# A change to a kernel

A Trainium2 kernel in raw Bass. Each change is traced through the code before it is run; then its result is given, and at the end why.

## The inputs

The reference program's inputs, by name, type and shape:

~~~text
r_user_rep: float32 [512, 512]
r_indices: int32 [512, 50]
L0_rec_item_embeddings: float32 [12500, 512]
L0_rec_W_fuse: float32 [1024, 512]
L0_rec_b_fuse: float32 [512]
L0_rec_W_proj: float32 [512, 12500]
L0_rec_b_proj: float32 [12500]
~~~

## The kernel

This version passes the check below. Parts that the changes do not touch are left out, as marked.

~~~python
from contextlib import ExitStack
import concourse.bass as bass
from concourse import mybir
P = 128
F32 = mybir.dt.float32
F32R = mybir.dt.float32r
I32 = mybir.dt.int32
ALU = mybir.AluOpType
ACT = mybir.ActivationFunctionType
AX_X = mybir.AxisListType.X
TILES = 4
HK = 4
CHUNK = 500
# ... lines 14 to 33 stand in the diff
def retrieval_scores(nc, user_t_in, indices, table, w_fuse, b_fuse, last_item, w_proj, b_proj, out):
    H, B = user_t_in.shape
    K = indices.shape[1] // TILES
    V = table.shape[0]
    CHUNKS = V // CHUNK
# ... lines 39 to 45 stand in the diff
    out_dram = out.rearrange("(t p) v -> t p v", p=P)
    out_pairs = out.rearrange("(q s p) v -> s p q v", q=2, s=2, p=P)
    with ExitStack() as ctx:
        def sb(name, shape, dt=F32):
            return ctx.enter_context(nc.sbuf_tensor(name, shape, dt))
        def sem(name):
            return ctx.enter_context(nc.semaphore(name))
        w_hi = sb("w_hi", [P, 2 * UNITS, 2, CHUNK], F32R)
# ... lines 54 to 64 left out
        out_sb = sb("out_sb", [P, OUT_SLOTS, CHUNK])
        key_left = sb("key_left", [P, 2, K])
        key_sorted = sb("key_sorted", [P, SORTED])
        mask = sb("mask", [P, TILES, SORTED])
        rows = sb("rows", [P, TILES, COLUMNS + 1], I32)
        lap_row = sb("lap_row", [P, TILES], I32)
        n_inner = sb("n_inner", [P, TILES])
        most = sb("most", [P, TILES])
        over = sb("over", [P, 2, TILES])
# ... lines 74 to 79 stand in the diff
            def fb(name, shape, dt=F32):
                return first.enter_context(nc.sbuf_tensor(name, shape, dt))
            w0_hi = fb("w0_hi", [P, HK, CHUNK], F32R)
            w0_lo = fb("w0_lo", [P, HK, CHUNK], F32R)
            ring = fb("ring", [P, RING, H])
# ... lines 85 to 87 left out
            wf_ret = fb("wf_ret", [P, HK, H])
            ret_t = fb("ret_t", [P, HK, P])
# ... lines 90 to 101 left out
        pair_out = [part_out[:, 0, :, :], part_out[:, 1, :, :], out_sb[:, 0:2, :]]
        pairs_ps = [ctx.enter_context(nc.psum_tensor(f"pair{i}", [P, 2, 512], F32)) for i in range(4)]
        banks = [pairs_ps[i // 2][:, i % 2, :] for i in range(8)]
        idx = out_sb[:, 0, 0:TILES * K].bitcast(I32)
        key = out_sb[:, 0, TILES * K:2 * TILES * K]
        flags = out_sb[:, 1, 0:TILES * K]
# ... lines 108 to 119 stand in the diff
        first_idx_landed = sem("first_idx_landed")
        idx_landed = sem("idx_landed")
        user_landed = [sem(f"user_landed{k}") for k in range(HK)]
# ... lines 123 to 130 left out
        bias_landed = [sem(f"bias_landed{s}") for s in range(BIAS_SLOTS)]
        out_stored = [sem(f"out_stored{s}") for s in range(OUT_SLOTS)]
        slot_landed = [sem(f"slot_landed{p}") for p in range(RING)]
# ... lines 134 to 139 stand in the diff
        ident_ready = sem("ident_ready")
        dve_step = sem("dve_step")
        rows_ready = sem("rows_ready")
        rest_ready = sem("rest_ready")
        counted = sem("counted")
        counts_moved = sem("counts_moved")
        laps_ready = sem("laps_ready")
        n_left_ready = sem("n_left_ready")
        mask_ready = sem("mask_ready")
        kept_ready = sem("kept_ready")
        added = sem("added")
        home_added = sem("home_added")
        last_added = sem("last_added")
        slot_summed = sem("slot_summed")
        user_fused = sem("user_fused")
        ret_turned = sem("ret_turned")
        ret_ready = sem("ret_ready")
        fused = sem("fused")
# ... lines 158 to 160 left out
        lo_ready = sem("lo_ready")
        projected = sem("projected")
        evacuated = sem("evacuated")
        first_evacuated = sem("first_evacuated")
# ... lines 165 to 181 left out
        sum_kept = sem("sum_kept")
        b_seeded = sem("b_seeded")
        c_seeded = sem("c_seeded")
# ... lines 185 to 193 stand in the diff
            return (w_hi, w_lo)[of][:, 2 * (c - 1) + k // 2, :, :]
        def chunk_rows(of, c, k):
            if c % RESIDENT == 0:
# ... lines 197 to 208 left out
            return {B11: b_block(i, 0, 0), B21: b_block(i, 1, 0), B22: b_block(i, 1, 1), T3: b_block(i, 0, 1),
                    T1: t_sums[:, 0, :, :], T2: t_sums[:, 1, :, :], T4: t_sums[:, 1, :, :]}[u]
        def units_made(i, u):
# ... lines 212 to 225 stand in the diff
            return wide_ps[(TURN_EVERY * t + c) % 3]
        def group_of(t, c):
            return TILES * c + t if c >= RESIDENT else RESIDENT * t + c
        def wait_evacuated(engine, g):
            if g < RESIDENT:
                engine.wait_ge(first_evacuated, g + 1)
# ... lines 232 to 234 left out
        @block.sync
        def _(sp):
# ... lines 237 to 243 stand in the diff
                sp.dma_start(bias[:, c % BIAS_SLOTS:c % BIAS_SLOTS + 1, 0:CHUNK],
                             bp_dram[:, c * CHUNK:(c + 1) * CHUNK].unsqueeze(1).to_broadcast([P, 1, CHUNK]))\
                  .then_inc(bias_landed[c % BIAS_SLOTS], 16)
            def store(t, c):
                g = group_of(t, c)
                wait_evacuated(sp, g)
                sp.dma_start(out_dram[t, :, c * CHUNK:(c + 1) * CHUNK], out_sb[:, g % OUT_SLOTS, :])\
                  .then_inc(out_stored[g % OUT_SLOTS], 16)
            sp.dma_start(idx[:, 0:K], indices[:, 0:K]).then_inc(first_idx_landed, 16)
            for k in range(HK):
                sp.dma_start(wf_user[:, k, :], wf_dram[0, :, k, :]).then_inc(wf_user_landed[k], 16)
                if k == 0:
                    sp.dma_start(idx[:, K:TILES * K], indices[:, K:TILES * K]).then_inc(idx_landed, 16)
            sp.dma_start(last_rows[:], last_item.to_broadcast([P, H])).then_inc(last_landed, 16)
            load_chunk(0)
            sp.wait_ge(total_zeroed, 1)
            for row in (0, LO_ROW):
                sp.dma_start(bias_rows[row:row + RESIDENT, :],
                             b_proj[0:RESIDENT * CHUNK].rearrange("(c n) -> c n", n=CHUNK))\
# ... lines 263 to 281 stand in the diff
            def load_pair(i):
                for j in range(2):
                    for k in range(2):
                        load_block(i, k, j)
            def load_pair_bias(i):
                for j in range(2):
                    c = pair_chunk(i, j)
                    sp.dma_start(pair_bias[i % 2][j].unsqueeze(1),
                                 bp_dram[:, c * CHUNK:(c + 1) * CHUNK].unsqueeze(1).to_broadcast([P, 1, CHUNK]))\
                      .then_inc(pair_bias_landed[i % 2][j], 16)
            def store_pair(i, n):
# ... lines 293 to 295 left out
                sp.wait_ge(pair_evacuated, e + 1)
                sp.dma_start(out_pairs[half, :, :, c * CHUNK:(c + 1) * CHUNK], pair_out[e % OUT_SLOTS])\
                  .then_inc(pair_stored[e % OUT_SLOTS], 16)
            for c in range(RESIDENT):
# ... lines 300 to 302 left out
                if c == 1:
                    sp.wait_ge(lo_ready, 2 * RESIDENT)
# ... lines 305 to 308 left out
            sp.wait_ge(f_ready, HK * TILES)
# ... lines 310 to 312 left out
            for c in range(RESIDENT):
                store(3, c)
                if c == 1:
                    sp.wait_ge(lo_ready, 2 * (RESIDENT + 1))
# ... lines 317 to 320 left out
                if c == 4:
                    sp.wait_ge(s_lo_ready, 2)
# ... lines 323 to 332 left out
            for i in range(ROUNDS):
                if i + 2 < ROUNDS:
                    sp.wait_ge(unit_lo, units_made(i, B22))
# ... lines 336 to 344 left out
            for q in range(2):
                sp.wait_ge(last_evacuated, q + 1)
                c = CHUNKS - 1
                sp.dma_start(out_dram[2 * q, :, c * CHUNK:(c + 1) * CHUNK], pair_out[(4 * ROUNDS - 1) % OUT_SLOTS][:, q, :])\
                  .then_inc(last_stored, 16)
            for s in range(OUT_SLOTS):
                sp.wait_ge(out_stored[s], 16 * len(range(s, TILES * (RESIDENT + 1), OUT_SLOTS)))
                sp.wait_ge(pair_stored[s], 16 * len(range(s, 4 * ROUNDS - 1, OUT_SLOTS)))
            sp.wait_ge(last_stored, 32)
        @block.gpsimd
        def _(pool):
# ... lines 356 to 361 stand in the diff
            def gather(to, column, **how):
                return nc.gpsimd.indirect_dma_start(
# ... lines 364 to 374 stand in the diff
                elif j > last_add(u):
                    pool.wait_ge(ret_turned, u + 1)
                else:
                    pool.wait_ge(added, adds_done(u, j))
            def gather_home(t):
                if t:
                    pool.wait_ge(home_added, t)
                gather(home[:], rows[:, t, 0:1]).then_inc(home_landed[t], 16)
            def more_laps(t):
# ... lines 384 to 409 stand in the diff
                act.dma_start(user_t[:, k, :], user_dram[k]).then_inc(user_landed[k], 16)
            def split_hi(c, halves=(0, 1)):
                for h in halves:
                    act.wait_ge(w_landed[raw_of(c)][h], 16 * raw_uses(c))
                    if c >= RESIDENT and h == 0:
                        act.wait_ge(projected, group_of(TILES - 1, c - RESIDENT) + 1)
                    nc.scalar.copy(chunk_unit(0, c, 2 * h), raws[raw_of(c)][:, 2 * h:2 * h + 2, :])\
                      .then_inc(hi_ready, 1)
            def keep(i):
                nc.scalar.activation(kept[i], ident[:], ACT.Copy, scale=mask[:, 0, DVE_FIRST + i + 1:DVE_FIRST + i + 2])\
                  .then_inc(kept_ready, 1)
            def mean(t):
                act.wait_ge(ret_turned, t + 1)
                if t:
                    act.wait_ge(fused, HK * t)
                for k in range(HK):
                    nc.scalar.mul(ret_t[:, k, :], turn_bank(t)[:, k * P:(k + 1) * P], 1.0 / K).then_inc(ret_ready, 1)
            def fused_hi(t, parts=range(HK)):
                for n in parts:
                    act.wait_ge(fused, HK * t + n + 1)
                    nc.scalar.activation(f_hi[:, t, n, :], fused_ps[n][:, t * P:(t + 1) * P], ACT.Identity,
                                         bias=bf_col[:, n:n + 1]).then_inc(f_hi_ready, 1)
            def keep_last(j):
                act.wait_ge(mask_ready, 2)
                act.wait_ge(fused, HK)
                nc.scalar.activation(ret_t[:, j, :], ident[:], ACT.Copy,
                                     scale=mask[:, 1, last_add(1) + j + 2:last_add(1) + j + 3]).then_inc(kept_ready, 1)
            def evacuate_first(c):
# ... lines 438 to 440 left out
                nc.scalar.copy(out_sb[:, c % OUT_SLOTS, :], group_bank(0, c)[:, 0:CHUNK]).then_inc(first_evacuated, 1)
            def store_first(c):
                act.wait_ge(first_evacuated, c + 1)
# ... lines 444 to 449 left out
            nc.scalar.copy(bias_pick, ident[:, 0:RESIDENT]).then_inc(bias_hi_ready, 1)
            act.wait_ge(bias_hi_ready, 1)
            nc.scalar.copy(bias_pick[LO_ROW:LO_ROW + RESIDENT, :],
                           ident[LO_ROW:LO_ROW + RESIDENT, LO_ROW:LO_ROW + RESIDENT]).then_inc(bias_hi_ready, 1)
# ... lines 454 to 457 left out
            split_hi(2, (0,))
            mean(0)
            split_hi(2, (1,))
            split_hi(3, (0,))
            act.wait_ge(bf_landed, 16)
            fused_hi(0)
            split_hi(3, (1,))
            for c in range(RESIDENT):
# ... lines 466 to 480 stand in the diff
            def s_hi_of(q):
                act.wait_ge(s_summed, q + 1)
                nc.scalar.copy(s_hi[:, q, :, :, :].rearrange("p a k n -> p (a k n)"),
                               s_sum[:, :, :].rearrange("p a n -> p (a n)")).then_inc(s_hi_ready, 1)
            def unit_hi_of(i, u):
                if u in (B11, B21):
                    act.wait_ge(pair_landed[pair_raw(i, 0)][u == B21], 16 * pair_loads(i))
                elif u == B22:
# ... lines 489 to 559 left out
        def _(dve):
            steps = [0]
            def then(instruction):
                steps[0] += 1
                instruction.then_inc(dve_step, 1)
                dve.wait_ge(dve_step, steps[0])
            def keys(a, b):
                here, raw = key[:, a:b], idx[:, a:b]
# ... lines 568 to 575 stand in the diff
                    if t == 0:
                        nc.vector.tensor_scalar(rows[:, t, 8 * n:8 * n + 8], top, -1.0, None, ALU.mult)\
                          .then_inc(rows_ready, 1)
                    rest = key_left[:, n % 2, :]
                    then(nc.vector.match_replace(out=rest, in_to_replace=top, in_values=src, imm_value=-float(LAST)))
                    src = rest
                if t:
                    nc.vector.tensor_scalar(rows[:, t, 0:SORTED], key_sorted[:], -1.0, None, ALU.mult)\
# ... lines 584 to 591 stand in the diff
                dve.wait_ge(rows_ready, SORTED // 8 + t)
# ... lines 593 to 616 stand in the diff
                if t == 0 and i == 0:
                    nc.vector.tensor_scalar(total_ps[:], here, mask[:, 0, 1:2], None, ALU.mult).then_inc(added, 1)
# ... lines 619 to 625 stand in the diff
                if i == last_add(t):
                    dve.wait_ge(ret_turned, t)
                nc.vector.scalar_tensor_tensor(total[:] if i == last_add(t) else total_ps[:], here,
                                               mask[:, t, i + 1:i + 2], total_ps[:], ALU.mult, ALU.add).then_inc(added, 1)
            def add_last(t):
                share = n_left[:, t:t + 1]
                if t == 0:
                    dve.wait_ge(added, adds_done(0, DVE_FIRST - 1))
                    nc.vector.scalar_tensor_tensor(total_ps[:], last_rows[:], share, total_ps[:], ALU.mult, ALU.add)\
# ... lines 635 to 638 left out
                else:
                    dve.wait_ge(added, adds_done(t - 1, last_add(t - 1)))
                nc.vector.tensor_scalar(total_ps[:], last_rows[:], share, None, ALU.mult).then_inc(last_added, 1)
# ... lines 642 to 655 stand in the diff
            def split_lo(c, halves=(0, 1)):
                for h in halves:
                    dve.wait_ge(hi_ready, 2 * c + h + 1)
                    raw, hi, lo = raws[raw_of(c)], chunk_unit(0, c, 2 * h), chunk_unit(1, c, 2 * h)
                    step = 1 if c < RESIDENT else 2
                    for k in range(0, 2, step):
                        m = nc.vector.tensor_tensor(lo[:, k:k + step, :], raw[:, 2 * h + k:2 * h + k + step, :],
                                                    hi[:, k:k + step, :].bitcast(F32), ALU.subtract)
                    m.then_inc(lo_ready, 1)
# ... lines 665 to 669 left out
            def fused_lo(t, parts=range(HK)):
                for n in parts:
                    dve.wait_ge(f_hi_ready, HK * t + n + 1)
                    nc.vector.scalar_tensor_tensor(f_lo[:, t, n, :], fused_ps[n][:, t * P:(t + 1) * P],
                                                   bf_col[:, n:n + 1], f_hi[:, t, n, :].bitcast(F32),
                                                   ALU.add, ALU.subtract).then_inc(f_ready, 1)
            def evacuate(t, c):
# ... lines 677 to 680 left out
                if c < RESIDENT:
                    ps, row = group_bank(t, c), bias[:, c, 0:CHUNK]
                    if t == 1:
                        dve.wait_ge(bias_landed[c], 16)
                else:
                    ps, row = single_ps[t], one_bias[:, 0:CHUNK]
                    if t == 0:
                        dve.wait_ge(one_bias_landed, 16)
                nc.vector.tensor_tensor(out_sb[:, g % OUT_SLOTS, :], ps[:, 0:CHUNK], row, ALU.add).then_inc(evacuated, 1)
# ... lines 690 to 692 left out
            def s_sums(q):
# ... lines 694 to 698 left out
                nc.vector.tensor_tensor(f_sum[:, :, :].rearrange("p a n -> p (a n)"),
                                        f_hi[:, 2 * q:2 * q + 2, :, :].rearrange("p t k n -> p (t k n)").bitcast(F32),
                                        f_lo[:, 2 * q:2 * q + 2, :, :].rearrange("p t k n -> p (t k n)").bitcast(F32),
                                        ALU.add).then_inc(f_summed, 1)
                dve.wait_ge(f_summed, q + 1)
                nc.vector.tensor_tensor(s_sum[:, 0, :], f_of[1][0], f_of[1][1], ALU.add).then_inc(s_step, 1)
                nc.vector.tensor_tensor(s_sum[:, 2, :], f_of[0][0], f_of[1][0], ALU.subtract)
                dve.wait_ge(s_step, 2 * q + 1)
                nc.vector.tensor_tensor(s_sum[:, 1, :], s_sum[:, 0, :], f_of[0][0], ALU.subtract).then_inc(s_step, 1)
                dve.wait_ge(s_step, 2 * q + 2)
                nc.vector.tensor_tensor(s_sum[:, 3, :], f_of[0][1], s_sum[:, 1, :], ALU.subtract).then_inc(s_summed, 1)
            def s_lo_of(q):
                dve.wait_ge(s_hi_ready, q + 1)
                nc.vector.tensor_tensor(s_lo[:, q, :, :, :].rearrange("p a k n -> p (a k n)"),
                                        s_sum[:, :, :].rearrange("p a n -> p (a n)"),
                                        s_hi[:, q, :, :, :].rearrange("p a k n -> p (a k n)").bitcast(F32),
                                        ALU.subtract).then_inc(s_lo_ready, 1)
# ... lines 716 to 740 left out
            def evacuate_pair(i, n):
                e = 4 * i + n
                if n == 0:
                    dve.wait_ge(c_done, i + 1)
                    dve.wait_ge(sum_kept, 3 * i + 1)
                    ps, with_it = c_ps, kept_sums[0]
                elif n == 1:
                    dve.wait_ge(b_done, 2 * i + 1)
                    dve.wait_ge(sum_kept, 3 * i + 3)
                    ps, with_it = b_ps, kept_sums[0]
                elif n == 2:
                    dve.wait_ge(a_done, 4 * i + 4)
                    ps, with_it = a_ps[i % 2], pair_bias[i % 2][0].unsqueeze(1).to_broadcast([P, 2, CHUNK])
                else:
                    dve.wait_ge(b_done, 2 * i + 2)
                    ps, with_it = b_ps, kept_sums[1]
                if e >= OUT_SLOTS:
                    dve.wait_ge(pair_stored[e % OUT_SLOTS], 16 * (e // OUT_SLOTS))
                elif e == 2:
                    for s in range(2):
# ... lines 761 to 766 stand in the diff
            dve.wait_ge(idx_landed, 16)
# ... lines 768 to 815 stand in the diff
                        elif c == 1:
                            s_lo_of(0)
                            split_lo(RESIDENT, (0,))
                        elif c == 2:
                            split_lo(RESIDENT, (1,))
                            s_sums(1)
                        elif c == 3:
                            unit_lo_of(0, B11)
                            s_lo_of(1)
                        elif c == 5:
                            t_sum(0, 1)
                            t_sum(0, 2)
                        elif c == 6:
                            t_sum(0, 3)
                            unit_lo_of(0, T2)
                        elif c == 7:
                            t_sum(0, 4)
# ... lines 833 to 839 stand in the diff
            unit_lo_of(0, T3)
            for t in range(TILES):
# ... lines 842 to 874 left out
            for q in range(2):
                dve.wait_ge(last_done, q + 1)
                nc.vector.tensor_tensor(pair_out[e % OUT_SLOTS][:, q, :], b_ps[:, q, 0:CHUNK], kept_sums[1][:, q, :],
                                        ALU.add).then_inc(last_evacuated, 1)
        @block.tensor
        def _(pe):
            def user_part(k):
# ... lines 882 to 889 stand in the diff
            def sum_in(rows_in, taken, first=False, last=False, ps=first_ps):
                for k in range(HK):
                    m = nc.tensor.matmul(ps[:, k * P:(k + 1) * P], rows_in[:, k * P:(k + 1) * P], taken,
                                         start=(first and k == 0), stop=last, skip_group_check=True)
                return m
            def turn_sum(t):
                wait_evacuated(pe, group_of(t - 1, RESIDENT - 3))
                if t == 1:
                    for j in range(PE_LAST):
                        i = last_add(1) + 1 + j
# ... lines 900 to 909 stand in the diff
            def fuse(t):
                if t == 0:
                    pe.wait_ge(wf_ret_landed, 16)
                for n in range(HK):
# ... lines 914 to 918 left out
                    m.then_inc(fused, 1)
            def project(t, c, ps, first=False, halfway=None, begun=False):
                for k in range(HK):
                    if (begun or c == RESIDENT and t == 0) and k % 2 == 0:
                        pe.wait_ge(lo_ready, 2 * c + k // 2 + 1)
# ... lines 924 to 928 left out
                    for f, w, begin in ((f_hi, hi, k == 0 and not begun), (f_hi, lo, False), (f_lo, hi, False)):
                        m = nc.tensor.matmul(ps[:, 0:CHUNK], f[:, t, k, :], w, start=begin,
                                             stop=(f is f_lo and k == HK - 1))
                m.then_inc(projected, 1)
            def project_resident(t, c, halfway=None):
# ... lines 934 to 969 stand in the diff
                    halfway = t + 1 if c == RESIDENT - 1 and t + 1 < TILES else None
                    project_resident(t, c, halfway)
# ... lines 972 to 975 left out
            def block_product(i, u, ps, rows_of, start=False, stop=False, pairs=range(2)):
                pe.wait_ge(unit_lo, units_made(i, u))
                for q in pairs:
                    for k in range(2):
                        f, f_rest = rows_of(q, k)
                        hi, lo = unit(0, i, u)[:, k, :], unit(1, i, u)[:, k, :]
                        nc.tensor.matmul(ps[:, q, 0:CHUNK], f, hi, start=start and k == 0, stop=False,
                                         skip_group_check=True)
                        nc.tensor.matmul(ps[:, q, 0:CHUNK], f, lo, start=False, stop=False, skip_group_check=True)
                        m = nc.tensor.matmul(ps[:, q, 0:CHUNK], f_rest, hi, start=False, stop=stop and k == 1,
                                             skip_group_check=True)
# ... lines 987 to 1043 left out
~~~

## The check

Each version is built for the chip and then run in the instruction-level simulator with its race detector on. The run must end, and the outputs must be finite and agree with the reference within bounds. A version can fail by a data race, a semaphore race, a deadlock, NaN or inf, wrong values, a read of memory that it has not written, or a refusal by the build. The simulator fills memory that was never written with NaN and refuses most reads of bytes that still belong to an earlier tile.

## Change 1, to the kernel above

~~~diff
--- before.py
+++ after.py
@@ -14,20 +14,22 @@
 RESIDENT = 8
 ROUNDS = 8
 UNITS = 7
-PASSING = 17
-STATIC = PASSING + 1
-BASE = STATIC + 1
+SLOTS = (11, 11, 17, 17)
+LISTING = 2
+LISTED = 7
 SORTED = 24
 RING = 9
-HOME_AT = 8
-LAPS_AT = 13
-DVE_FIRST = 11
-PE_FIRST = PASSING - DVE_FIRST
-PE_LAST = 3
-USER_PACE = 6
+USES = tuple(n + (t < LISTING) for t, n in enumerate(SLOTS))
+START = tuple(sum(USES[:t]) for t in range(TILES))
+HOME_AT = (4, 4, 8, 8)
+LAPS_AT = (8, 8, 13, 13)
+DVE_FIRST = 6
+PE_FIRST = SLOTS[0] - DVE_FIRST
+PE_LAST = 2
 AHEAD = 5
 TURN_EVERY = RESIDENT + 1
-HOME_AFTER = 12
+HOME_AFTER = (0, 5, 12, 12)
+FAR = 1024.0
 OUT_SLOTS = 3
 BIAS_SLOTS = 8
 LO_ROW = 32
@@ -39,7 +41,7 @@
     LAST = V - 1
     COLUMNS = SORTED + K
     assert B == TILES * P and H == HK * P and V % CHUNK == 0 and CHUNKS == RESIDENT + 1 + 2 * ROUNDS
-    assert BASE < SORTED < K and AHEAD + 2 * (RESIDENT - 2) == PASSING
+    assert max(SLOTS) + 2 < SORTED < K and AHEAD + 2 * (RESIDENT - 2) == SLOTS[-1] and SLOTS[0] + 2 + LISTED <= SORTED
     user_dram = user_t_in.rearrange("(k p) n -> k p n", p=P)
     wf_dram = w_fuse.rearrange("(s k p) n -> s p k n", s=2, p=P)
     bp_dram = b_proj.rearrange("(a v) -> a v", a=1)
@@ -74,6 +76,14 @@
         taken = sb("taken", [P, 2, TILES])
         laps_i = sb("laps_i", [1, TILES], I32)
         n_left = sb("n_left", [P, TILES])
+        extras = sb("extras", [P, LISTING])
+        too_many = sb("too_many", [P, LISTING])
+        offset = sb("offset", [P, LISTING])
+        spot = sb("spot", [P, LISTING, LISTED])
+        listing = sb("listing", [P, LISTING, LISTED, 2])
+        list_row = sb("list_row", [P, LISTING], I32)
+        list_token = sb("list_token", [P, LISTING])
+        ones = sb("ones", [P, 1])
         bf_col = sb("bf_col", [P, HK])
         ident = sb("ident", [P, P])
         with ExitStack() as first:
@@ -108,12 +118,19 @@
         bias_rows = total[:, 0:CHUNK]
         bias_split = f_lo[:, TILES - 1, :, :].rearrange("p k n -> p (k n)")[:, 0:CHUNK]
         bias_pick = f_hi[:, TILES - 1, 0, 0:RESIDENT]
-        kept = ([ret_t[:, k, :] for k in range(HK)] + [out_sb[:, 2, j * P:(j + 1) * P] for j in range(3)]
-                + [out_sb[:, 1, CHUNK - P:CHUNK]])
+        kept = [ret_t[:, k, :] for k in range(HK)] + [out_sb[:, 2, j * P:(j + 1) * P] for j in range(2)]
+        places = out_sb[:, 2, 2 * P:3 * P]
+        scratch = wf_ret[:, :, :].rearrange("p k n -> p (k n)")
+        spots = scratch[:, 0:LISTING * LISTED * P].rearrange("p (t j m) -> p t j m", t=LISTING, j=LISTED)
+        later = scratch[:, (LISTING * LISTED) * P:(LISTING * LISTED + 1) * P]
+        places_i = scratch[:, (LISTING * LISTED + 1) * P:(LISTING * LISTED + 2) * P].bitcast(I32)
+        token = listing[:, 0, 0, 1:2]
         fused_ps = banks[0:HK]
         total_ps = banks[4]
         wide_ps = banks[5:8]
         first_ps = wide_ps[2]
+        offset_ps = wide_ps[0][:, 0:2 * LISTING]
+        list_ps = wide_ps[1][:, 0:2 * LISTING]
         single_ps = banks[0:TILES]
         b_ps, c_ps = pairs_ps[0], pairs_ps[1]
         a_ps = pairs_ps[2:4]
@@ -134,6 +151,12 @@
         home_landed = [sem(f"home_landed{t}") for t in range(TILES)]
         lap_row_set = [sem(f"lap_row_set{t}") for t in range(TILES)]
         lap_ready = sem("lap_ready")
+        numbered = sem("numbered")
+        places_ready = sem("places_ready")
+        spots_ready = sem("spots_ready")
+        packed = sem("packed")
+        listed = sem("listed")
+        list_kept = sem("list_kept")
         padded = sem("padded")
         zeroed = sem("zeroed")
         total_zeroed = sem("total_zeroed")
@@ -185,9 +208,9 @@
         pair_evacuated = sem("pair_evacuated")
         pair_stored = [sem(f"pair_stored{s}") for s in range(OUT_SLOTS)]
         def raw_of(c):
-            return c if c < 4 else c % 2
+            return c % 4
         def raw_uses(c):
-            return 1 if c < 4 else c // 2
+            return c // 4 + 1
         def chunk_unit(of, c, k):
             if c % RESIDENT == 0:
                 return (w0_hi, w0_lo)[of][:, k:k + 2, :]
@@ -212,14 +235,16 @@
             return UNITS * i + u + 1
         def pair_loads(i):
             return i // 2 + 1
+        def static(t):
+            return SLOTS[t] + 1
         def place(t, i):
-            return (PASSING * t + i) % RING
+            return (START[t] + i) % RING
         def slot_uses(t, i):
-            return (PASSING * t + i) // RING + 1
+            return (START[t] + i) // RING + 1
         def last_add(t):
-            return PASSING - 1 - PE_LAST if t == 1 else PASSING - 1
+            return SLOTS[t] - 1 - PE_LAST if t == 1 else SLOTS[t] - 1
         def adds_done(t, i):
-            return (0, DVE_FIRST, DVE_FIRST + PASSING - PE_LAST, DVE_FIRST + 2 * PASSING - PE_LAST)[t] + i + 1
+            return (DVE_FIRST if t else 0) + sum(last_add(u) + 1 for u in range(1, t)) + i + 1
         def turn_bank(t):
             return wide_ps[(TURN_EVERY * t - 1) % 3] if t else first_ps
         def group_bank(t, c):
@@ -237,7 +262,7 @@
             def load_chunk(c):
                 for h in range(2):
                     if c >= 4:
-                        sp.wait_ge(lo_ready, 2 * (c - 4 if c < 6 else c - 2) + h + 1)
+                        sp.wait_ge(lo_ready, 2 * (c - 4) + h + 1)
                     sp.dma_start(raws[raw_of(c)][:, 2 * h:2 * h + 2, :], w_proj[c, :, 2 * h:2 * h + 2, :])\
                       .then_inc(w_landed[raw_of(c)][h], 16)
             def load_bias(c):
@@ -263,19 +288,16 @@
                   .then_inc(bias_rows_landed, 16)
             sp.dma_start(bf_col[:], b_fuse).then_inc(bf_landed, 16)
             load_chunk(1)
+            sp.wait_ge(packed, LISTING)
             sp.dma_start(wf_ret[:], wf_dram[1]).then_inc(wf_ret_landed, 16)
             sp.wait_ge(user_fused, 1)
-            load_chunk(2)
-            sp.wait_ge(slot_landed[place(0, PASSING - 1)], 16 * slot_uses(0, PASSING - 1))
-            for c in range(3, 8):
+            sp.wait_ge(slot_landed[place(0, SLOTS[0] - 1)], 16 * slot_uses(0, SLOTS[0] - 1))
+            for c in range(2, RESIDENT):
                 load_chunk(c)
-            for c in range(RESIDENT):
-                if c == RESIDENT - 3:
-                    sp.wait_ge(lo_ready, 8)
-                if c >= RESIDENT - 3:
-                    sp.wait_ge(first_evacuated, c + 1)
-                    for b in range(3 * (c - RESIDENT + 3), min(3 * (c - RESIDENT + 4), BIAS_SLOTS)):
-                        load_bias(b)
+            for b in range(BIAS_SLOTS):
+                if b % HK == 0:
+                    sp.wait_ge(lo_ready, 2 * (RESIDENT - 1 + b // HK))
+                load_bias(b)
             def load_block(i, k, j):
                 sp.dma_start(b_block(i, k, j), w_proj[pair_chunk(i, j), :, 2 * k:2 * k + 2, :])\
                   .then_inc(pair_landed[pair_raw(i, j)][k], 16)
@@ -356,6 +378,8 @@
             nc.gpsimd.memset(ident[:], 0.0).then_inc(zeroed, 1)
             nc.gpsimd.memset(rows[:, :, COLUMNS:COLUMNS + 1], 0).then_inc(padded, 1)
             nc.gpsimd.memset(total[:], 0.0).then_inc(total_zeroed, 1)
+            nc.gpsimd.iota(places_i, pattern=[[1, P]], base=1, channel_multiplier=0).then_inc(numbered, 1)
+            nc.gpsimd.iota(list_row[:, 0:1], pattern=[[0, 1]], base=1, channel_multiplier=1).then_inc(numbered, 1)
             pool.wait_ge(zeroed, 1)
             nc.gpsimd.affine_select(out=ident[:], in_=ident[:], compare_op=ALU.not_equal, fill=1.0, base=0,
                                     pattern=[[-1, P]], channel_multiplier=1).then_inc(ident_ready, 1)
@@ -364,11 +388,12 @@
                     out=to, out_offset=None, in_=table,
                     in_offset=bass.IndirectOffsetOnAxis(ap=column, axis=0), **how)
             def place_free(t, i):
-                q = PASSING * t + i - RING
+                q = START[t] + i - RING
                 if q < 0:
                     return
-                u, j = q // PASSING, q % PASSING
-                if u == 0 and j == PASSING - 1:
+                u = max(u for u in range(TILES) if START[u] <= q)
+                j = q - START[u]
+                if u == 0 and j == SLOTS[0]:
                     pool.wait_ge(ret_turned, 1)
                 elif u == 0 and j >= DVE_FIRST:
                     pool.wait_ge(slot_summed, j - DVE_FIRST + 1)
@@ -384,26 +409,28 @@
                 if t == 0:
                     pool.wait_ge(laps_ready, 1)
                 pool.wait_ge(rest_ready, t + 1)
-                laps = pool.value_load(laps_i[0:1, t:t + 1], min_val=2, max_val=COLUMNS - PASSING)
+                laps = pool.value_load(laps_i[0:1, t:t + 1], min_val=2, max_val=COLUMNS - SLOTS[t])
                 with pool.Fori(1, laps) as lap:
                     pool.wait_ge(lap_row_set[t], lap)
                     pool.wait_ge(home_landed[t], lap * 16)
                     pool.sem_inc(lap_ready, 1)
                     gather(home[:], lap_row[:, t:t + 1], compute_op=ALU.add).then_inc(home_landed[t], 16)
             for t in range(TILES):
-                for i in range(PASSING):
+                for i in range(USES[t]):
                     if t == 0 and (i == 0 or (i + 1) % 8 == 0):
                         pool.wait_ge(rows_ready, (i + 1) // 8 + 1)
                     elif i == 0:
                         pool.wait_ge(rows_ready, SORTED // 8 + t)
-                    if i == HOME_AT:
+                    if i == HOME_AT[t]:
                         gather_home(t)
-                    if i == LAPS_AT:
+                    if i == LAPS_AT[t]:
                         more_laps(t)
+                    if i == SLOTS[t]:
+                        pool.wait_ge(listed, t + 1)
                     place_free(t, i)
                     skip = {} if t == 0 and i < RING else {"bounds_check": LAST - 1, "oob_is_err": False}
-                    gather(ring[:, place(t, i), :], rows[:, t, i + 1:i + 2], **skip)\
-                        .then_inc(slot_landed[place(t, i)], 16)
+                    gather(ring[:, place(t, i), :], list_row[:, t:t + 1] if i == SLOTS[t] else rows[:, t, i + 1:i + 2],
+                           **skip).then_inc(slot_landed[place(t, i)], 16)
         @block.scalar
         def _(act):
             for k in range(HK):
@@ -466,15 +493,12 @@
                 if c == RESIDENT - 1:
                     mean(1)
                 evacuate_first(c)
-                if c == RESIDENT - 1:
-                    fused_hi(1)
                 if c < PE_LAST:
                     keep_last(c)
                 store_first(c)
                 if c < 4:
-                    split_hi(4 + c // 2, (c % 2,))
-                elif c < 6:
-                    split_hi(c + 2)
+                    split_hi(c + 4)
+            fused_hi(1)
             for t in range(2, TILES):
                 mean(t)
                 fused_hi(t)
@@ -568,8 +592,18 @@
                 then(nc.vector.tensor_scalar(here, raw, 0.0, float(V), ALU.is_lt, ALU.mult))
                 then(nc.vector.scalar_tensor_tensor(here, raw, float(LAST), here, ALU.min, ALU.add))
                 then(nc.vector.tensor_scalar(here, here, 0.0, -1.0, ALU.max, ALU.mult))
+            def number():
+                dve.wait_ge(numbered, 1)
+                then(nc.vector.tensor_copy(places, places_i))
+                dve.wait_ge(numbered, 2)
+                then(nc.vector.tensor_copy(listing[:, :, :, 1].rearrange("p t j -> p (t j)"),
+                                           list_row[:, 0:1].to_broadcast([P, LISTING * LISTED])))
+                nc.vector.tensor_scalar(ones[:], token, 0.0, None, ALU.is_gt).then_inc(places_ready, 1)
+                nc.vector.tensor_scalar(later, places, token, None, ALU.is_gt).then_inc(places_ready, 1)
+            def key_of(t):
+                return key[:, t * K:(t + 1) * K] if t < LISTING else rows[:, t, SORTED:COLUMNS].bitcast(F32)
             def sort(t):
-                src = key[:, t * K:(t + 1) * K]
+                src = key_of(t)
                 for n in range(SORTED // 8):
                     top = key_sorted[:, 8 * n:8 * n + 8]
                     then(nc.vector.max(top, src))
@@ -584,8 +618,11 @@
                       .then_inc(rows_ready, 1)
                 nc.vector.tensor_scalar(mask[:, t, :], key_sorted[:], -float(LAST), None, ALU.is_gt)\
                   .then_inc(mask_ready, 1)
-                nc.vector.tensor_scalar(lap_row[:, t:t + 1], key_sorted[:, STATIC:STATIC + 1], -1.0, None, ALU.mult)\
+                nc.vector.tensor_scalar(lap_row[:, t:t + 1], key_sorted[:, static(t):static(t) + 1], -1.0, None, ALU.mult)\
                   .then_inc(lap_row_set[t], 1)
+                if t < LISTING:
+                    then(nc.vector.tensor_scalar(listing[:, t, :, 0], key_sorted[:, static(t) + 1:static(t) + 1 + LISTED],
+                                                 float(LAST), None, ALU.add))
                 nc.vector.tensor_scalar(rows[:, t, SORTED:COLUMNS], src, -1.0, None, ALU.mult)\
                   .then_inc(rest_ready, 1)
                 dve.wait_ge(mask_ready, t + 1)
@@ -593,24 +630,58 @@
                 dve.wait_ge(rest_ready, t + 1)
             def count():
                 then(nc.vector.tensor_scalar(flags, key[:], -float(LAST), None, ALU.is_gt))
-                nc.vector.tensor_reduce(n_inner[:], flags.rearrange("p (t k) -> p t k", k=K), AX_X, ALU.add)\
+                then(nc.vector.tensor_reduce(n_inner[:], flags.rearrange("p (t k) -> p t k", k=K), AX_X, ALU.add))
+                nc.vector.tensor_scalar(extras[:], n_inner[:, 0:LISTING], -float(static(0) + 1), 0.0, ALU.add, ALU.max)\
                   .then_inc(counted, 1)
+                then(nc.vector.tensor_copy(rows[:, LISTING:TILES, SORTED:COLUMNS].bitcast(F32),
+                                           key[:, LISTING * K:TILES * K].rearrange("p (t k) -> p t k", k=K)))
             def count_columns():
+                first, rest = most[:, 0:LISTING], most[:, LISTING:TILES]
+                base = static(TILES - 1) + 1
                 dve.wait_ge(counts_moved, 1)
                 then(nc.vector.tensor_reduce(most[:], first_ps[:, :].rearrange("a (t p) -> a t p", p=P), AX_X, ALU.max))
-                nc.vector.tensor_scalar(over[:, 0, :], most[:], BASE + 0.5, float(SORTED - BASE), ALU.is_gt, ALU.mult)
-                then(nc.vector.tensor_scalar(over[:, 1, :], most[:], SORTED + 0.5, float(K), ALU.is_gt, ALU.mult))
-                then(nc.vector.scalar_tensor_tensor(most[:], over[:, 0, :], float(BASE), over[:, 1, :],
-                                                    ALU.add, ALU.add))
-                nc.vector.tensor_scalar(laps_i[:], most[0:1, :], float(PASSING), None, ALU.subtract).then_inc(laps_ready, 1)
+                nc.vector.tensor_scalar(over[:, 0, LISTING:TILES], rest, base + 0.5, float(SORTED - base),
+                                        ALU.is_gt, ALU.mult)
+                then(nc.vector.tensor_scalar(over[:, 0, 0:LISTING], first, static(0) + 1 + LISTED + 0.5, None, ALU.is_gt))
+                nc.vector.tensor_scalar(over[:, 1, LISTING:TILES], rest, SORTED + 0.5, float(K), ALU.is_gt, ALU.mult)
+                then(nc.vector.scalar_tensor_tensor(too_many[:], offset_ps[:, LISTING:2 * LISTING], P + 0.5,
+                                                    over[:, 0, 0:LISTING], ALU.is_gt, ALU.max))
+                nc.vector.scalar_tensor_tensor(offset[:], too_many[:], FAR, offset_ps[:, 0:LISTING], ALU.mult, ALU.add)
+                nc.vector.tensor_scalar(first, too_many[:], float(COLUMNS - static(0) - 1), float(static(0) + 1),
+                                        ALU.mult, ALU.add)
+                then(nc.vector.scalar_tensor_tensor(rest, over[:, 0, LISTING:TILES], float(base),
+                                                    over[:, 1, LISTING:TILES], ALU.add, ALU.add))
+                nc.vector.tensor_scalar(laps_i[:, 0:LISTING], most[0:1, 0:LISTING], float(SLOTS[0]), None, ALU.subtract)\
+                  .then_inc(laps_ready, 1)
+                nc.vector.tensor_scalar(laps_i[:, LISTING:TILES], most[0:1, LISTING:TILES], float(SLOTS[-1]), None,
+                                        ALU.subtract).then_inc(laps_ready, 1)
             def count_left():
+                then(nc.vector.tensor_tensor(taken[:, 1, :], n_inner[:], most[:], ALU.min))
                 then(nc.vector.tensor_scalar(taken[:, 0, :], n_inner[:], 1.0, None, ALU.max))
-                then(nc.vector.scalar_tensor_tensor(taken[:, 1, :], n_inner[:], float(STATIC), taken[:, 0, :],
-                                                    ALU.max, ALU.subtract))
+                for a, b in ((0, LISTING), (LISTING, TILES)):
+                    m = nc.vector.scalar_tensor_tensor(taken[:, 1, a:b], taken[:, 1, a:b], float(static(a)),
+                                                       taken[:, 0, a:b], ALU.max, ALU.subtract)
+                then(m)
                 nc.vector.scalar_tensor_tensor(n_left[:], taken[:, 1, :], float(K), most[:], ALU.add, ALU.subtract)\
                   .then_inc(n_left_ready, 1)
                 dve.wait_ge(n_left_ready, 1)
                 dve.wait_ge(last_landed, 16)
+            def list_spots(t):
+                then(nc.vector.scalar_tensor_tensor(spot[:, t, :], places[:, 0:LISTED], offset[:, t:t + 1],
+                                                    mask[:, t, static(t) + 1:static(t) + 1 + LISTED], ALU.add, ALU.mult))
+                nc.vector.tensor_tensor(spots[:, t, :, :], places.unsqueeze(1).to_broadcast([P, LISTED, P]),
+                                        spot[:, t, :].unsqueeze(2).to_broadcast([P, LISTED, P]), ALU.is_equal)\
+                  .then_inc(spots_ready, 1)
+            def list_rows(t):
+                dve.wait_ge(packed, t + 1)
+                nc.vector.tensor_scalar(list_row[:, t:t + 1], list_ps[:, 2 * t:2 * t + 1], -1.0, float(LAST),
+                                        ALU.mult, ALU.add).then_inc(listed, 1)
+                then(nc.vector.tensor_copy(list_token[:, t:t + 1], list_ps[:, 2 * t + 1:2 * t + 2]))
+            def list_taken(t):
+                if t:
+                    dve.wait_ge(fused, HK)
+                nc.vector.tensor_scalar(ret_t[:, PE_LAST, :] if t else kept[PE_FIRST], places, list_token[:, t:t + 1],
+                                        None, ALU.is_equal).then_inc(list_kept, 1)
             def add(t, i):
                 here = ring[:, place(t, i), :]
                 dve.wait_ge(slot_landed[place(t, i)], 16 * slot_uses(t, i))
@@ -619,7 +690,7 @@
                     return
                 if i == 0:
                     dve.wait_ge(last_added, t + 1)
-                elif t and i == HOME_AFTER + 1:
+                elif t and i == HOME_AFTER[t] + 1:
                     dve.wait_ge(home_added, t + 1)
                 else:
                     dve.wait_ge(added, adds_done(t, i - 1))
@@ -642,14 +713,14 @@
             def add_home(t):
                 if t == 0:
                     dve.wait_ge(padded, 1)
-                laps = dve.value_load(laps_i[0:1, t:t + 1], min_val=2, max_val=COLUMNS - PASSING)
+                laps = dve.value_load(laps_i[0:1, t:t + 1], min_val=2, max_val=COLUMNS - SLOTS[t])
                 if t == 0:
                     dve.wait_ge(last_added, 1)
                 else:
-                    dve.wait_ge(added, adds_done(t, HOME_AFTER))
+                    dve.wait_ge(added, adds_done(t, HOME_AFTER[t]))
                 with dve.Fori(1, laps) as lap:
                     dve.wait_ge(home_landed[t], lap * 16 + 16)
-                    nc.vector.tensor_copy(lap_row[:, t:t + 1], rows[:, t, bass.ds(lap + STATIC, 1)])\
+                    nc.vector.tensor_copy(lap_row[:, t:t + 1], rows[:, t, bass.ds(lap + static(t), 1)])\
                       .then_inc(lap_row_set[t], 1)
                 dve.wait_ge(home_landed[t], laps * 16)
                 nc.vector.tensor_tensor(total_ps[:] if t else total[:], total_ps[:], home[:], ALU.add).then_inc(home_added, 1)
@@ -761,6 +832,7 @@
                         dve.wait_ge(out_stored[s], 16 * len(range(s, TILES * (RESIDENT + 1), OUT_SLOTS)))
                 nc.vector.tensor_tensor(pair_out[e % OUT_SLOTS], ps[:, :, 0:CHUNK], with_it, ALU.add)\
                   .then_inc(pair_evacuated, 1)
+            number()
             dve.wait_ge(first_idx_landed, 16)
             keys(0, K)
             sort(0)
@@ -768,48 +840,61 @@
             keys(K, TILES * K)
             count()
             sort(1)
-            sort(2)
-            sort(3)
-            for i in range(5):
-                add(0, i)
             count_columns()
+            list_spots(0)
+            add(0, 0)
+            add(0, 1)
+            list_rows(0)
+            list_taken(0)
+            add(0, 2)
+            add(0, 3)
+            list_spots(1)
+            add(0, 4)
+            add(0, 5)
             bias_lo()
-            add(0, 5)
-            add(0, 6)
-            split_lo(0, (0,))
-            add(0, 7)
-            add(0, 8)
-            split_lo(0, (1,))
-            add(0, 9)
-            add(0, 10)
             count_left()
             add_last(0)
-            split_lo(1, (0,))
-            dve.wait_ge(laps_ready, 1)
+            dve.wait_ge(laps_ready, 2)
             add_home(0)
-            split_lo(1, (1,))
+            split_lo(0)
+            list_rows(1)
+            split_lo(1)
             add_last(1)
-            split_lo(2)
+            fused_lo(0, (0, 1))
+            split_lo(2, (0,))
+            fused_lo(0, (2, 3))
+            list_taken(1)
+            split_lo(2, (1,))
+            split_lo(3)
+            sort(2)
             add(1, 0)
-            fused_lo(0, (0, 1))
-            split_lo(3, (0,))
-            fused_lo(0, (2, 3))
-            split_lo(3, (1,))
-            for i in range(1, 5):
+            add(1, 1)
+            split_lo(4)
+            add(1, 2)
+            add(1, 3)
+            split_lo(5)
+            add(1, 4)
+            add(1, 5)
+            add_home(1)
+            split_lo(6)
+            for i in range(6, last_add(1) + 1):
                 add(1, i)
+            split_lo(7)
             for t in range(TILES):
                 for c in range(RESIDENT):
-                    if t + 1 < TILES and c < RESIDENT - 2:
-                        for i in range(AHEAD + 2 * c, min(AHEAD + 2 * c + 1, last_add(t + 1)) + 1):
-                            add(t + 1, i)
-                        if AHEAD + 2 * c + 1 == HOME_AFTER:
+                    if t + 1 < TILES and t and c < RESIDENT - 2:
+                        add(t + 1, AHEAD + 2 * c)
+                        add(t + 1, AHEAD + 2 * c + 1)
+                        if AHEAD + 2 * c + 1 == HOME_AFTER[t + 1]:
                             add_home(t + 1)
-                    if t == 0 and c in (0, 1, 2, RESIDENT - 2):
-                        split_lo(min(c + 4, RESIDENT - 1))
+                    if t == 1 and c == 0:
+                        sort(3)
                     if t + 2 < TILES and c >= RESIDENT - 2:
                         if c == RESIDENT - 2:
                             add_last(t + 2)
                         add_pair(t + 2, 2 * (c - RESIDENT + 2))
+                    if c == RESIDENT - 1 and t == 0:
+                        fused_lo(t + 1)
                     if t == TILES - 1:
                         if c == 0:
                             s_sums(0)
@@ -833,7 +918,7 @@
                             unit_lo_of(0, B21)
                     if t:
                         evacuate(t, c)
-                    if c == RESIDENT - 1 and t + 1 < TILES:
+                    if c == RESIDENT - 1 and t in (1, 2):
                         fused_lo(t + 1)
                 if t + 2 < TILES:
                     add(t + 2, 4)
@@ -882,8 +967,6 @@
                 pe.wait_ge(user_landed[k], 16)
                 pe.wait_ge(wf_user_landed[k], 16)
                 for n in range(HK):
-                    if k == HK - 1:
-                        pe.wait_ge(slot_landed[place(0, USER_PACE + n)], 16 * slot_uses(0, USER_PACE + n))
                     m = nc.tensor.matmul(fused_ps[n][:, :], wf_user[:, k, n * P:(n + 1) * P], user_t[:, k, :],
                                          start=(k == 0), stop=(k == HK - 1))
                 return m
@@ -900,10 +983,13 @@
                         pe.wait_ge(kept_ready, PE_FIRST + j + 1)
                         pe.wait_ge(slot_landed[place(1, i)], 16 * slot_uses(1, i))
                         sum_in(ring[:, place(1, i), :], ret_t[:, j, :], first=(j == 0), ps=turn_bank(1))
+                    pe.wait_ge(list_kept, 2)
+                    pe.wait_ge(slot_landed[place(1, SLOTS[1])], 16 * slot_uses(1, SLOTS[1]))
+                    sum_in(ring[:, place(1, SLOTS[1]), :], ret_t[:, PE_LAST, :], ps=turn_bank(1))
                     pe.wait_ge(added, adds_done(1, last_add(1)))
                     sum_in(total[:], ident[:], last=True, ps=turn_bank(1)).then_inc(ret_turned, 1)
                     return
-                pe.wait_ge(added, adds_done(t, PASSING - 1))
+                pe.wait_ge(added, adds_done(t, last_add(t)))
                 for k in range(HK):
                     m = nc.tensor.transpose(turn_bank(t)[:, k * P:(k + 1) * P], total[:, k * P:(k + 1) * P], ident[:])
                 m.then_inc(ret_turned, 1)
@@ -934,36 +1020,51 @@
                 g = group_of(t, c)
                 if t and c < 2:
                     wait_evacuated(pe, g - 2)
-                elif g >= 3 and not (t and c == 2):
+                elif g >= 3:
                     wait_evacuated(pe, g - 3)
                 if g == 0:
                     pe.wait_ge(bias_lo_ready, 1)
+                    pe.wait_ge(listed, LISTING)
                 if t == 0:
                     nc.tensor.matmul(group_bank(t, c)[:, 0:CHUNK],
                                      bias_pick[:, c:c + 1].to_broadcast([P, P]),
                                      bias_split, start=True, stop=False)
                 project(t, c, group_bank(t, c), first=(c == 0), halfway=halfway, begun=(t == 0))
             def sum_slot(i):
-                pe.wait_ge(kept_ready, i - DVE_FIRST + 1)
+                if i < SLOTS[0]:
+                    pe.wait_ge(kept_ready, i - DVE_FIRST + 1)
+                else:
+                    pe.wait_ge(list_kept, 1)
                 pe.wait_ge(slot_landed[place(0, i)], 16 * slot_uses(0, i))
-                return sum_in(ring[:, place(0, i), :], kept[i - DVE_FIRST], first=(i == DVE_FIRST), last=(i == PASSING - 1))
+                return sum_in(ring[:, place(0, i), :], kept[i - DVE_FIRST], first=(i == DVE_FIRST), last=(i == SLOTS[0]))
+            def pack_list(t):
+                pe.wait_ge(spots_ready, t + 1)
+                for j in range(LISTED):
+                    m = nc.tensor.matmul(list_ps[:, 2 * t:2 * t + 2], spots[:, t, j, :], listing[:, t, j, :],
+                                         start=(j == 0), stop=(j == LISTED - 1), skip_group_check=True)
+                m.then_inc(packed, 1)
             user_part(0)
-            user_part(1)
             pe.wait_ge(ident_ready, 1)
             pe.wait_ge(counted, 1)
             for t in range(TILES):
-                m = nc.tensor.matmul(first_ps[:, t * P:(t + 1) * P], n_inner[:, t:t + 1].to_broadcast([P, P]), ident[:],
-                                     start=True, stop=True)
-            m.then_inc(counts_moved, 1)
+                nc.tensor.matmul(first_ps[:, t * P:(t + 1) * P], n_inner[:, t:t + 1].to_broadcast([P, P]), ident[:],
+                                 start=True, stop=True)
+            pe.wait_ge(places_ready, 2)
+            nc.tensor.matmul(offset_ps[:, 0:LISTING], later, extras[:], start=True, stop=True)
+            nc.tensor.matmul(offset_ps[:, LISTING:2 * LISTING], ones[:, 0:1].to_broadcast([P, P]), extras[:],
+                             start=True, stop=True).then_inc(counts_moved, 1)
+            user_part(1)
+            pack_list(0)
             user_part(2)
+            pack_list(1)
             user_part(3).then_inc(user_fused, 1)
-            pe.wait_ge(laps_ready, 1)
-            for i in range(DVE_FIRST, PASSING):
-                if i == PASSING - 1:
+            pe.wait_ge(laps_ready, 2)
+            for i in range(DVE_FIRST, USES[0]):
+                if i == SLOTS[0]:
                     pe.wait_ge(home_added, 1)
                     sum_in(total[:], ident[:])
                 m = sum_slot(i)
-                m.then_inc(slot_summed if i < PASSING - 1 else ret_turned, 1)
+                m.then_inc(slot_summed if i < SLOTS[0] else ret_turned, 1)
             fuse(0)
             for t in range(TILES):
                 for c in range(RESIDENT):
~~~

### Trace

1. Hunks in order.
- Constants: SLOTS (11,11,17,17), USES (12,12,17,17), START (0,12,24,41), RING 9, DVE_FIRST 6, PE_FIRST 5, PE_LAST 2.
- New small SBUF tensors: extras, too_many, offset, spot, listing, list_row, list_token, ones.
- `places` in out_sb slot 2; `spots`, `later`, `places_i` in wf_ret; offset_ps and list_ps in wide banks 0 and 1.
- Semaphores numbered, places_ready, spots_ready, packed, listed, list_kept.
- raw_of becomes c % 4; place arithmetic goes by START.
- SP: chunk waits, `packed` before wf_ret, bias loads by lo_ready.
- Pool: two iotas, one listed gather per tile 0 and 1.
- ACT: split_hi(c + 4), fused_hi(1) after the loop.
- DVE: number, key_of, listing, counting, list_*, a new order, late sort(2) and sort(3).
- PE: offset matmuls, pack_list, listed slots, extra waits.

2. Scratch size: 14·128 = 1792 for spots, later to 1920, places_i to 2048 = HK·H. It fits exactly. Does the wf_ret DMA overwrite live data? SP waits `packed, LISTING`; both packs and, earlier on PE, the `later` matmul are then complete, and places_i was read in number() under `then`. Ordered.

3. Ring. (0,9), (0,10), (0,11) give q = 0, 1, 2 and wait added 1, 2, 3. (1,0) gives q=3, added 4. (1,3) gives q=6, slot_summed 1; (1,7) gives q=10, slot_summed 5; (1,8) gives q=11, the j == SLOTS[0] branch, ret_turned 1. (1,9) gives u=1, j=0, adds_done(1,0)=7. (2,5) gives j=8=last_add(1), added 15; (2,6) to (2,8) give j=9..11, ret_turned 2. (2,9) waits adds_done(2,0)=16. Every consumer matches its slot.

4. Can Pool and DVE deadlock over laps? For tile 0 more_laps stands before slot 8; DVE reaches add_home(0) needing only slots 0..5. For tile 1 it stands before slot 8, while add_home(1) follows add(1,5). gather_home(1) waits home_added 1, given by add_home(0), which needs nothing of tile 1. For tile 2 laps stand at 13 and add_home(2) follows add(2,12), c=3. The listed gather waits listed t+1; list_rows(1) follows split_lo(0), whose inputs do not depend on Pool slots beyond (0,10), issued already. No cycle.

5. laps_i is now written in two parts. Pool waits laps_ready 1 only at t=0, where columns 0:2 suffice. For tiles 2 and 3 is the second part ordered? Pool passed rows_ready 5 from sort(2), far later on DVE behind many completed `then` waits. Ordered. DVE itself waits laps_ready 2.

6. PSUM. list_rows signals `listed`, then reads list_ps once more for list_token. Can PE write that bank meanwhile? For t=0, pack_list(1) waits spots_ready 2, and list_spots(1) comes after that copy's `then`. For t=1, the next writer of wide bank 1 is the bias matmul of project(0,1), issued after project(0,0). That projection reads f_lo[:,0], whose writer fused_lo(0) follows list_rows(1) on DVE. Its f_ready wait is in left-out lines, but those lines are unchanged and f_lo needed it before. Offset_ps in bank 0 is read before laps_ready; project(0,0) waits listed 2. first_ps is reused after laps_ready 2. The start flag of pack_list(1) clears bits only, as the PSUM page of the Trainium skill states, and tile 0's columns were read already.

7. `places` shares out_sb slot 2 with evacuate_first(2). The last reader is list_taken(1). Group 2 needs lo_ready 6, from split_lo(2,(1,)), placed after list_taken(1). The VectorE queue is strict FIFO per the Trainium skill, so the increment at 6 follows that read. list_taken(1) also waits fused 4, so kept matrices and mean(0) data in ret_t[:,2] are spent; mean(1) waits ret_turned 2, after PE read it. kept[5], at 128:256, is clear of places at 256:384.

8. Does list_taken(1) block DVE for ever? fused 4 needs mean(0) on ACT, behind split_hi(2,(0,)), hence chunk 2. SP loads it after user_fused and slot_landed[1] ≥ 32, the gather (0,10), needing added 2. ret_turned 1 needs home_added 1 and list_kept 1, both earlier on DVE. It proceeds.

9. Splits. split_lo(4) waits hi_ready 10, ACT's split_hi(4) after evacuate_first(0); group 0 needs lo_ready 2. split_lo(7) needs group 3, lo_ready 8, already given. raw_uses: chunk 8 is the third on raw 0, 48. Bias loads 0..3 wait lo_ready 14 (chunks 0..6 split) and 4..7 wait 16. The layout of raws against bias is left out; four rows of 500 equal one raw, so these waits fit bias lying over raws 2 and 3.

10. Values. `later[p,m]` is m+1 > p+1, so offset is an exclusive prefix of extras = max(n−13,0). Sorted columns: 0 home, 1..11 slots, 12 lap, 13..19 listed, and 20 ≤ 24. spot is offset+j+1 where masked; an empty position packs 0, giving row LAST, skipped by bounds LAST−1, and token 0 matches no place. The skipped ring row holds an older finite row (places 2 and 5 both used before) times zero. n_left: n=15, most=13 gives max(13,12)−15+K−13 = K−15, right; n=5 gives 12−5+K−13 = K−6, with the lap adding one last row, right; n=0 gives K−2, with home and lap, right. Overflow sets most = COLUMNS and offset beyond 1024, so the list is empty and laps take COLUMNS−11, equal to max_val.

11. Late sorts: keys of tiles 2 and 3 are copied to rows[:, 2:4, SORTED:COLUMNS] under `then` before out_sb slot 0 is reused. In sort, max and match_replace read them before the final write; columns gathered lie outside or come after. Pool for tile 3 waits rows_ready 6, and sort(3) at t=1,c=0 precedes add_last(3).

12. count_columns hazards: over[:,0,0:2] is under `then` before too_many; too_many before offset; rest after over[:,1]. Each stt takes at most one PSUM tensor input. New SBUF is about 212 bytes before padding; the total cannot be formed.

13. Turn 1: kept_ready 6 and 7 from keep_last, list_kept 2, slots (1,9..11), then added 15. ACT issues mean(1) only at c=7, before which the keeps are done. The new wait at t, c=2 (g−3) repeats what c=1 already met.

14. No fault appears. The riskiest access is `places` under evacuate_first(2), closed by `split_lo(2, (1,))` after `list_taken(1)`; next is the list_token read after `listed`, closed by fused_lo(0) following it. The forecast is a pass, with left-out aliasing the remaining doubt.

Verdict before the run: it passes the check (chance of passing: 77 in 100).

### Result

The version passed the check. It also gave the right result on a Trainium2 chip.

## Why change 1 passed

A near version failed with a data race:

~~~text
RaceCondition: Single-core race (core 0)
WRITE(out_sb) without proper synchronization with prior op READ(out_sb) which is DVE instruction #90, but this WRITE is only synchronized with DVE instructions through #89.
Prior Instruction I-1294 : DVE TensorScalarPtr wait:S[fused]>=4 out=[dt.float32@ret_t_set+256:[[512, 128], [1, 128]]] in=[dt.float32@out_sb_set+1256:[[1500, 128], [1, 128]], dt.float32@list_token_set+1:[[2, 128], [1, 1]]] op0=AluOpType.is_equal reverse0=False op1=AluOpType.bypass reverse1=False apply_transpose=False is_tensor_scalar_addr=False is_scalar_tensor_tensor=False is_tensor_tensor_scan=False negate_second_output=False  update:S[list_kept]++1
[cut]
~~~

From that version to this one:

~~~diff
--- before.py
+++ after.py
@@ -864,6 +864,6 @@
             split_lo(2, (0,))
             fused_lo(0, (2, 3))
+            list_taken(1)
             split_lo(2, (1,))
-            list_taken(1)
             split_lo(3)
             sort(2)
~~~

The closest call is `places`, which is `out_sb[:, 2, 2 * P:3 * P]`. ScalarE's `evacuate_first(2)` overwrites it, because `c % OUT_SLOTS` is 2. Its last reader is `list_taken(1)` on VectorE.

No semaphore of its own joins the two. The order runs through `lo_ready`. In `project(0, 2)` the `begun` branch waits for `2 * c + k // 2 + 1`, which is 6 at k = 2, and the evacuation needs that projection. Increment 6 comes from `split_lo(2, (1,))`. In this version `list_taken(1)` stands before it on the same queue, so the wait covers the read too.

The near version put `list_taken(1)` after `split_lo(2, (1,))`. Its message fits. The read is at element 1256 = 2·500 + 256, it waits `fused` >= 4 and it writes `ret_t` at 256 = `PE_LAST` · 128. The write is synchronized only through #89, likely the last subtraction of `split_lo(2, (1,))`, while the read is #90. The printed part does not name the writer, which is likely `evacuate_first(2)`.

The deciding rule is that a semaphore wait on a compute instruction's increment covers that instruction and the compute before it on that engine, not what comes after. The message states it as "only synchronized with DVE instructions through #89". The Trainium skill's account of a strictly FIFO VectorE queue supports it.

The trace in hindsight. The forecast was right. Step 7 decided it: it named `places` under `evacuate_first(2)`, took `lo_ready` 6 from `split_lo(2, (1,))` and saw that `list_taken(1)` stands before it. The near run confirms that exact dependence.

The recounts hold: added 15 for (2,5), 16 for (2,9), 48 for chunk 8, K−15, K−6 and K−2, and 212 bytes.

Step 6 rested on a left-out `f_ready` wait. Step 9 guessed the layout of bias over the raw chunks. Step 12 left the space total open. The pass settles the space question and shows no fault in the other two under the checker, though the hidden lines stay unread. The separate chip run gave the right result.

To carry over. When a scratch tile shares bytes with an output slot and only another chain's semaphore orders the overwrite, find the exact increment the overwriting engine depends on and check that the last scratch read is issued before it on the signalling engine. Moving that read past the increment by one call removes the order.
